# A change to a kernel

A Trainium2 kernel in Tile for eight cores. Each change is traced through the code before it is run; then its result is given, and at the end why.

## The inputs

The reference program's inputs, by name, type and shape, before any split over the cores:

~~~text
x: bfloat16 [128, 128, 256]
adj: bfloat16 [128, 128, 128]
L0_gnn_w_se: bfloat16 [3, 256]
L0_gnn_b_se: bfloat16 [3]
L0_gnn_conv1_w: bfloat16 [256, 256, 1]
L0_gnn_bn1_g: bfloat16 [256]
L0_gnn_bn1_b: bfloat16 [256]
L0_gnn_bn1_m: bfloat16 [256]
L0_gnn_bn1_v: bfloat16 [256]
L0_gnn_conv2_w: bfloat16 [256, 256, 17]
L0_gnn_bn2_g: bfloat16 [256]
L0_gnn_bn2_b: bfloat16 [256]
L0_gnn_bn2_m: bfloat16 [256]
L0_gnn_bn2_v: bfloat16 [256]
L0_gnn_w_msg: bfloat16 [256, 256]
L0_gnn_b_msg: bfloat16 [256]
L0_gnn_w_ih: bfloat16 [768, 512]
L0_gnn_b_ih: bfloat16 [768]
L0_gnn_w_hh: bfloat16 [768, 256]
L0_gnn_b_hh: bfloat16 [768]
L1_gnn_W1: bfloat16 [5, 256, 512]
L1_gnn_b1: bfloat16 [5, 512]
L1_gnn_W2: bfloat16 [5, 512, 256]
L1_gnn_b2: bfloat16 [5, 256]
L1_gnn_fusion_w: bfloat16 [5]
~~~

## The kernel

This version passes the check below. Parts that the changes do not touch are left out, as marked.

~~~python
import numpy as np
import ml_dtypes
import concourse.bass as bass
import concourse.tile as tile
from concourse import mybir
from concourse.replica_groups import get_cc_xor_peer_info
BF = mybir.dt.bfloat16
F32 = mybir.dt.float32
ALU = mybir.AluOpType
ACT = mybir.ActivationFunctionType
AX = mybir.AxisListType
RG = [list(range(8))]
EPS = 1e-5
GROUPS = [list(range(25)), list(range(9)), [0, 9, 10, 11, 12, 13, 14],
          [6, 7, 8, 12, 13, 14], [3, 4, 5, 9, 10, 11]]
GN = [25, 9, 7, 6, 6]
GOFF = [0, 100, 136, 164, 188, 212]
NC_ = 212
def input_shard_spec():
    ax = ("core_a", "core_b", "hbm")
    return {"x": (ax, None, None), "adj": (ax, None, None)}
def _tables():
# ... lines 23 to 36 left out
    t["eye32"] = np.tile(np.eye(32), (4, 1))
# ... lines 38 to 42 left out
    gid = np.array([g for g in range(1, 5) for _ in range(4 * GN[g])])
    g1[:112] = (gid[:, None] == gid[None, :])
    for g in range(1, 5):
        g1[111 + g] = gid == g
# ... lines 47 to 62 left out
def kernel(tc, ins, outs):
    nc = tc.nc
    x, adj, out = ins["x"], ins["adj"], outs[0]
    MM, TR = nc.tensor.matmul, nc.tensor.transpose
    tab_np, toff = _tables()
# ... lines 68 to 70 left out
    with st:
        P = st.enter_context(tc.sbuf_pool(name="persist", bufs=1))
        C_cm = tc.sbuf_pool(name="conv", bufs=1)
        pp = tp = st.enter_context(tc.psum_pool(name="pp", bufs=8))
        tab = P.tile([128, tab_np.shape[1]], BF, name="tab")
        nc.sync.dma_start(out=tab[:, 0:128], in_=tab_d[:, 0:128])
        def T(k):
            o, w = toff[k]
            return tab[:, o:o + w]
        ident = T("ident")
        C = st.enter_context(C_cm)
        C2 = st.enter_context(tc.sbuf_pool(name="conv2", bufs=1))
        CW = st.enter_context(tc.sbuf_pool(name="cwork", bufs=2))
        nat_cm = tc.sbuf_pool(name="nat", bufs=1)
        N = nat_cm.__enter__()
        xt = P.tile([128, 4, 4, 256], BF, name="xt")
        xr = x.rearrange("(j g) (c n) d -> j n (g c) d", g=4, n=32)
        for gh in range(2):
            for j in range(4):
                eng = nc.sync if j % 2 == 0 else nc.scalar
                eng.dma_start(out=xt[32 * j:32 * j + 32, 2 * gh:2 * gh + 2].rearrange("p g c d -> p (g c) d"),
                              in_=xr[j, :, 8 * gh:8 * gh + 8])
        c1_n = C2.tile([128, 2, 256], BF, name="c1_n", offset=25600)
        nc.scalar.dma_start(out=c1_n[:], in_=ins["L0_gnn_conv1_w"].rearrange("(a p) i k -> p a (i k)", p=128))
        c2_n = C2.tile([128, 2, 256, 17], BF, name="c2_n", offset=0)
        nc.scalar.dma_start(out=c2_n[:, 0], in_=ins["L0_gnn_conv2_w"][0:128])
        vecA = P.tile([14, 128], BF, name="vecA")
        vecB = P.tile([40, 128], BF, name="vecB")
        vro = {}
        r = 0
        for nm, w_, pat in (("L0_gnn_bn1_g", 2, "(a p) -> a p"), ("L0_gnn_bn1_b", 2, "(a p) -> a p"),
                            ("L0_gnn_bn1_m", 2, "(a p) -> a p"), ("L0_gnn_bn1_v", 2, "(a p) -> a p"),
                            ("L0_gnn_w_se", 6, "s (k p) -> (s k) p"),
# ... lines 104 to 107 left out
            vro[nm] = r
            src = ins[nm].rearrange(pat, p=128)
            if r < 14:
                nc.gpsimd.dma_start(out=vecA[r:r + w_, :], in_=src)
            else:
                nc.sync.dma_start(out=vecB[r - 14:r - 14 + w_, :], in_=src)
            r += w_
        adjP = P.tile([128, 4, 32], BF, name="adjP")
        ar = adj.rearrange("(j g) n m -> j n g m", g=4)
        for j in range(4):
            nc.sync.dma_start(out=adjP[32 * j:32 * j + 32], in_=ar[j, 0:32, :, 0:32])
        nc.sync.dma_start(out=tab[:, 128:], in_=tab_d[:, 128:])
        nc.sync.dma_start(out=c2_n[:, 1], in_=ins["L0_gnn_conv2_w"][128:256])
        wmsg_n = C2.tile([128, 2, 256], BF, name="wmsg_n", offset=26624)
        nc.sync.dma_start(out=wmsg_n[:], in_=ins["L0_gnn_w_msg"].rearrange("(a p) i -> p a i", p=128))
        msgb = N.tile([128, 256], BF, name="msgb")
        nc.sync.dma_start(out=msgb[:], in_=ins["L0_gnn_b_msg"].rearrange("(o d) -> o d", o=1).broadcast_to([128, 256]))
        bse = P.tile([128, 3], BF, name="bse")
        nc.sync.dma_start(out=bse[:], in_=ins["L0_gnn_b_se"].rearrange("(o d) -> o d", o=1).broadcast_to([128, 3]))
        adj_n = N.tile([128, 8, 2, 128], BF, name="adj_n")
        nc.sync.dma_start(out=adj_n[:], in_=adj.rearrange("b n m -> (b n m)").rearrange("(q p r m) -> p q r m", p=128, r=2, m=128))
        whh_n = N.tile([128, 6, 256], BF, name="whh_n")
        nc.sync.dma_start(out=whh_n[:], in_=ins["L0_gnn_w_hh"].rearrange("(a p) i -> p a i", p=128))
        wih_n = N.tile([128, 6, 512], BF, name="wih_n")
        nc.sync.dma_start(out=wih_n[:], in_=ins["L0_gnn_w_ih"].rearrange("(a p) i -> p a i", p=128))
        w1 = P.tile([128, 5, 2, 512], BF, name="w1")
        w2 = P.tile([128, 5, 4, 256], BF, name="w2")
        fw = P.tile([128, 5], BF, name="fw")
        nc.sync.dma_start(out=fw[:], in_=ins["L1_gnn_fusion_w"].rearrange("(o d) -> o d", o=1).broadcast_to([128, 5]))
        P1 = P.tile([128, 4, NC_], BF, name="P1")
        P2a = P.tile([128, 4, 100], BF, name="P2a")
        P2b = P.tile([128, 4, 112], BF, name="P2b")
        SA = P.tile([128, 4, 256], BF, name="SA")
        SB = P.tile([128, 4, 256], BF, name="SB")
        o_ones, o_g1 = toff["ones"][0], toff["g1"][0]
        b2d = ins["L1_gnn_b2"]
        nc.sync.dma_start(out=P2a[100:101], in_=tab_d[0:1, o_ones:o_ones + 100].unsqueeze(1).broadcast_to([1, 4, 100]))
        nc.sync.dma_start(out=P2b[112:116], in_=tab_d[112:116, o_g1:o_g1 + 112].unsqueeze(1).broadcast_to([4, 4, 112]))
        nc.sync.dma_start(out=SA[100:101], in_=b2d[0:1, :].unsqueeze(1).broadcast_to([1, 4, 256]))
        nc.sync.dma_start(out=SB[112:116], in_=b2d[1:5, :].unsqueeze(1).broadcast_to([4, 4, 256]))
        mhalf = P.tile([128, 20], F32, name="mhalf")
        nc.gpsimd.memset(mhalf[:], -0.5)
        def rsqrt_eps(dst, var, n, shape_tmp):
            t = P.tile([128, n], F32, name=shape_tmp)
            nc.vector.tensor_scalar(out=t[:], in0=var, scalar1=EPS, scalar2=None, op0=ALU.add)
            return nc.gpsimd.tensor_tensor(out=dst, in0=t[:], in1=mhalf[:, 0:n], op=ALU.pow)
        c1p = C.tile([128, 2, 16, 4, 36], BF, name="c1p")
        nc.vector.memset(c1p[:, :, :, :, 0:2], 0.0)
        nc.vector.memset(c1p[:, :, :, :, 34:36], 0.0)
        AL = N.tile([128, 16, 32], BF, name="AL")
        AR = N.tile([128, 16, 32], BF, name="AR")
# ... lines 159 to 162 left out
        flip = [0]
        def evac(dst, src):
            flip[0] ^= 1
            if flip[0]:
                nc.vector.tensor_copy(dst, src)
            else:
                nc.scalar.copy(dst, src)
        def wtrans_unit(nat, na, w, k0, kk, ev=evac):
            ps = pp.tile([128, kk, na * 128], BF, name="wps", tag="pp")
            for k in range(kk):
                for a in range(na):
                    TR(ps[:, k, 128 * a:128 * a + 128], nat[:, a, 128 * (k0 + k):128 * (k0 + k) + 128], ident)
            ev(w[:, k0:k0 + kk, :], ps[:])
        hT = P.tile([128, 2, 16, 128], BF, name="hT")
        st6 = P.tile([128, 16, 6], F32, name="st6")
        mv = P.tile([128, 16, 2], F32, name="mv")
        rstd = P.tile([128, 16], F32, name="rstd")
        nmr = P.tile([128, 16], F32, name="nmr")
        xn = C2.tile([128, 4, 4, 256], BF, name="xn", offset=17408)
        hTv = hT[:].rearrange("p k (h j e) (c n) -> p k h e j c n", h=2, e=2, n=32)
        c1T = P.tile([128, 2, 256], BF, name="c1T")
        wmT = P.tile([128, 2, 256], BF, name="wmT")
        vT = P.tile([128, 54], F32, name="vT")
        bni = P.tile([128, 4], F32, name="bni")
        bsc = P.tile([128, 4], F32, name="bsc")
        bbi = P.tile([128, 4], F32, name="bbi")
        brz = P.tile([128, 4], F32, name="brz")
        wse = P.tile([128, 3, 2], BF, name="wse")
# ... lines 191 to 194 left out
        c2T = C.tile([128, 2, 17, 256], BF, name="c2T")
        ET = mybir.EngineType
        rts = [P.tile([128, 4], F32, name=f"rt{g}") for g in range(4)]
        def ln_stats(g):
            gs = slice(4 * g, 4 * g + 4)
            for c in range(4):
                nc.vector.bn_stats(out=st6[:, 4 * g + c, :], in_=xt[:, g, c, :])
            for c in range(4):
                nc.vector.bn_aggr(out=mv[:, 4 * g + c, :], in_=st6[:, 4 * g + c, :])
            nc.vector.tensor_scalar(out=rts[g][:], in0=mv[:, gs, 1], scalar1=EPS, scalar2=None, op0=ALU.add)
            nc.gpsimd.tensor_tensor(out=rstd[:, gs], in0=rts[g][:], in1=mhalf[:, 0:4], op=ALU.pow)
            if g < 3:
                nc.vector.tensor_scalar(out=nmr[:, gs], in0=mv[:, gs, 0], scalar1=-1.0, scalar2=None, op0=ALU.mult)
                nc.gpsimd.tensor_tensor(out=nmr[:, gs], in0=nmr[:, gs], in1=rstd[:, gs], op=ALU.mult)
        def ln_apply(g):
            for c in range(4):
                i = 4 * g + c
                if g < 3:
                    nc.scalar.activation(out=xn[:, g, c, :], in_=xt[:, g, c, :], func=ACT.Relu, bias=nmr[:, i:i + 1],
                                         scale=rstd[:, i:i + 1])
                else:
                    nc.vector.tensor_scalar(out=xn[:, g, c, :], in0=xt[:, g, c, :], scalar1=mv[:, i, 0:1],
                                            scalar2=rstd[:, i:i + 1], op0=ALU.subtract, op1=ALU.mult)
        def ln_trans(g):
            ps = pp.tile([128, 2, 4, 128], BF, name="tps", tag="pp")
            for c in range(4):
                for k in range(2):
                    TR(ps[:, k, c, :], xn[:, g, c, 128 * k:128 * k + 128], ident)
            return ps
        def ln_evac(g, ps):
            for k in range(2):
                nc.vector.tensor_scalar(out=hTv[:, k, g // 2, g % 2], in0=ps[:, k].rearrange("p c (j n) -> p j c n", n=32),
                                        scalar1=0.0, scalar2=None, op0=ALU.max)
        def bn_pow(i):
            v = vro[("L0_gnn_bn1_v", "L0_gnn_bn2_v")[i]]
            rsqrt_eps(bni[:, 2 * i:2 * i + 2], vT[:, v:v + 2], 2, f"bnt{i}")
        def bn_consts(i):
            q = ("L0_gnn_bn1_", "L0_gnn_bn2_")[i]
            sl = slice(2 * i, 2 * i + 2)
            vv = lambda nm: vT[:, vro[q + nm]:vro[q + nm] + 2]
            nc.vector.tensor_mul(bsc[:, sl], bni[:, sl], vv("g"))
            nc.vector.tensor_mul(bbi[:, sl], bsc[:, sl], vv("m"))
            nc.vector.tensor_sub(bbi[:, sl], vv("b"), bbi[:, sl])
        def conv1_unit(m, h, jp):
            b0 = 8 * h + 4 * jp
            ps = pp.tile([128, 4, 128], F32, name="c1ps", tag="pp")
            for k in range(2):
                MM(ps[:], c1T[:, k, 128 * m:128 * m + 128], hT[:, k, b0:b0 + 4, :], start=k == 0, stop=k == 1)
            return nc.scalar.activation(out=c1p[:, m, b0:b0 + 4, :, 2:34].rearrange("p b f s -> p b s f"),
                                        in_=ps[:].rearrange("p b (s f) -> p b s f", f=4), func=ACT.Relu,
                                        bias=bbi[:, m:m + 1], scale=bsc[:, m:m + 1])
        c2u = [(k, t0) for k in range(2) for t0 in range(0, 17, 4)]
        def c2_unit(eng):
            k, t0 = c2u.pop(0)
            tn = min(4, 17 - t0)
            ps = pp.tile([128, tn, 256], BF, name="c2ps", tag="pp")
            for t in range(tn):
                for a in range(2):
                    TR(ps[:, t, 128 * a:128 * a + 128], c2_n[:, a, 128 * k:128 * k + 128, t0 + t], ident)
            if eng is nc.scalar:
                nc.scalar.copy(c2T[:, k, t0:t0 + tn, :], ps[:])
            else:
                nc.vector.tensor_copy(c2T[:, k, t0:t0 + tn, :], ps[:])
        with tc.manual_schedule(engines={ET.PE, ET.Pool, ET.DVE, ET.Activation}):
            ln_stats(0)
            wtrans_unit(c1_n, 2, c1T, 0, 2, nc.scalar.copy)
            ps = pp.tile([128, 64], BF, name="vps", tag="pp")
            TR(ps[:, 0:14], vecA[:], ident[0:14, 0:14])
            ln_stats(1)
            nc.vector.tensor_copy(vT[:, 0:14], ps[:, 0:14])
# ... lines 265 to 275 left out
            nc.vector.tensor_copy(wse[:], vT[:, vro["w_se"]:vro["w_se"] + 6].rearrange("p (s k) -> p s k", k=2))
            conv1_unit(0, 0, 0)
            pg2 = ln_trans(2)
            conv1_unit(0, 0, 1)
            ln_apply(3)
            ln_evac(2, pg2)
            pg3 = ln_trans(3)
            conv1_unit(1, 0, 0)
            conv1_unit(1, 0, 1)
            ln_evac(3, pg3)
            ps = pp.tile([128, 64], BF, name="vps", tag="pp")
            TR(ps[:, 0:40], vecB[:], ident[0:40, 0:40])
            nc.vector.tensor_copy(vT[:, 14:54], ps[:, 0:40])
            bn_pow(1)
        front = tc.manual_schedule(engines={ET.PE, ET.Pool, ET.DVE, ET.Activation})
        front.__enter__()
        msg = N.tile([128, 16, 256], BF, name="msg")
        def msg_unit(q):
            ps = pp.tile([128, 2, 256], F32, name="mps", tag="pp")
            for i in range(2):
                b = 2 * q + i
                for k in range(2):
                    MM(ps[:, i, :], hT[:, k, b, :], wmT[:, k, :], start=k == 0, stop=k == 1)
            mt = msg[:, 2 * q:2 * q + 2, :]
            nc.vector.tensor_tensor(out=mt, in0=ps[:], in1=msgb[:].unsqueeze(1).broadcast_to([128, 2, 256]), op=ALU.add)
            nc.scalar.activation(out=mt, in_=mt, func=ACT.Relu)
        def s_unit():
            sps = pp.tile([128, 16, 3], F32, name="sps", tag="pp")
            for b in range(16):
                for k in range(2):
                    MM(sps[:, b, :], hT[:, k, b, :], wse[:, :, k], start=k == 0, stop=k == 1)
            yield
            sf = N.tile([128, 16, 3], F32, name="sf")
            nc.vector.tensor_tensor(out=sf[:], in0=sps[:], in1=bse[:].unsqueeze(1).broadcast_to([128, 16, 3]), op=ALU.add)
            yield
            nc.vector.tensor_copy(AR[:, :, 0:3], sf[:])
            yield
            nc.vector.tensor_scalar_mul(AL[:, :, 0:3], AR[:, :, 0:3], 2.0)
            s2 = N.tile([128, 16, 3], F32, name="s2")
            nc.vector.tensor_mul(s2[:], AR[:, :, 0:3], AR[:, :, 0:3])
            yield
            sq = N.tile([128, 16], F32, name="sq")
            nc.vector.reduce_sum(out=sq[:], in_=s2[:], axis=AX.X)
            yield
            sqh = AR[:, :, 5]
            nc.vector.tensor_copy(sqh, sq[:])
            yield
            sql = N.tile([128, 16], F32, name="sql")
            nc.vector.tensor_sub(sql[:], sq[:], sqh)
            yield
            nc.vector.tensor_copy(AR[:, :, 6], sql[:])
            yield
            nc.vector.tensor_scalar_mul(AL[:, :, 3:5], AR[:, :, 5:7], -1.0)
            yield
        ALT = N.tile([128, 4, 128], BF, name="ALT")
        ART = N.tile([128, 4, 128], BF, name="ART")
        E = N.tile([128, 4, 4, 128], BF, name="E")
        At = N.tile([128, 16, 128], BF, name="At")
        nmpT = P.tile([128, 2, 16, 128], BF, name="nmpT")
        def al_unit():
            ps = pp.tile([128, 2, 4, 128], BF, name="aps", tag="pp")
            for q, src in enumerate((AL, AR)):
                for g in range(4):
                    TR(ps[:, q, g, :], src[:, 4 * g:4 * g + 4, :], ident)
            nc.vector.tensor_copy(ALT[:], ps[:, 0])
            nc.scalar.copy(ART[:], ps[:, 1])
        def dist_unit(j):
            ps = pp.tile([128, 4, 128], F32, name="eps", tag="pp")
            sl = slice(32 * j, 32 * j + 32)
            for g in range(4):
                MM(ps[:, g, :], ALT[sl, g, :], ART[sl, g, :], start=True, stop=True, tile_position=(32 * j, 0))
            nc.scalar.activation(out=E[:, :, j, :], in_=ps[:], func=ACT.Exp)
        last_at = [None]
        def adj_unit(h):
            ps = pp.tile([128, 4, 2, 128], BF, name="adps", tag="pp")
            for q in range(4):
                for r in range(2):
                    TR(ps[:, q, r, :], adj_n[:, 2 * q + h, r, :], ident)
            for r in range(2):
                last_at[0] = nc.vector.tensor_mul(
                    At[:, 8 * h:8 * h + 8, :].rearrange("p b (n r) -> p r b n", r=2)[:, r],
                    E[:, 2 * h:2 * h + 2].rearrange("p g j (n r) -> p r (g j) n", r=2)[:, r],
                    ps[:, :, r, :].rearrange("p q (b n) -> p q b n", b=2))
        def nmp_unit(q, k):
            ps = pp.tile([128, 4, 128], F32, name="nps", tag="pp")
            for i in range(4):
                b = 4 * q + i
                MM(ps[:, i, :], msg[:, b, 128 * k:128 * k + 128], At[:, b, :], start=True, stop=True)
            evac(nmpT[:, k, 4 * q:4 * q + 4, :], ps[:])
        wihT = P.tile([128, 4, 768], BF, name="wihT")
        whhT = P.tile([128, 2, 768], BF, name="whhT")
        sel = T("sel")
        adjE = N.tile([128, 4, 32], BF, name="adjE")
        t5 = N.tile([128, 5, 4, 32], BF, name="t5")
        deg = N.tile([128, 20], F32, name="deg")
        dz = N.tile([128, 20], F32, name="dz")
        dinv = N.tile([128, 20], F32, name="dinv")
        Bn = N.tile([128, 20, 32], BF, name="Bn")
        BD = N.tile([128, 20, 4, 32], BF, name="BD")
        nw1 = P.tile([128, 1], F32, name="nw1")
        fe = P.tile([128, 5], F32, name="fe")
        nw0 = fe[:, 0:1]
        def deg_unit():
            nc.vector.tensor_tensor(out=adjE[:], in0=adjP[:], in1=T("eye32").unsqueeze(1).broadcast_to([128, 4, 32]), op=ALU.add)
            nc.vector.tensor_tensor(out=t5[:], in0=adjE[:].unsqueeze(1).broadcast_to([128, 5, 4, 32]),
                                    in1=T("pmask").rearrange("p (a m) -> p a m", m=32).unsqueeze(2).broadcast_to([128, 5, 4, 32]),
                                    op=ALU.mult)
            nc.vector.reduce_sum(out=deg[:], in_=t5[:].rearrange("p a g m -> p (a g) m"), axis=AX.X)
            nc.vector.tensor_scalar(out=dz[:], in0=deg[:], scalar1=0.0, scalar2=None, op0=ALU.is_equal)
            nc.vector.tensor_add(deg[:], deg[:], dz[:])
            nc.gpsimd.tensor_tensor(out=dinv[:], in0=deg[:], in1=mhalf[:], op=ALU.pow)
        def bd_unit():
            with tc.issue_after(last_at[0].ins):
                nc.vector.tensor_scalar(out=dz[:], in0=dz[:], scalar1=-1.0, scalar2=1.0, op0=ALU.mult, op1=ALU.add)
                nc.vector.tensor_mul(dinv[:], dinv[:], dz[:])
                nc.vector.tensor_tensor(out=Bn[:], in0=t5[:].rearrange("p a g m -> p (a g) m"),
                                        in1=dinv[:].unsqueeze(2).broadcast_to([128, 20, 32]), op=ALU.mult)
                for j in range(4):
                    nc.vector.tensor_scalar(out=BD[:, :, j, :], in0=Bn[:], scalar1=T("bmask")[:, j:j + 1], scalar2=None, op0=ALU.mult)
                fmx = N.tile([128, 1], F32, name="fmx")
                nc.vector.reduce_max(out=fmx[:], in_=fw[:], axis=AX.X)
                nfm = N.tile([128, 1], F32, name="nfm")
                nc.vector.tensor_scalar_mul(nfm[:], fmx[:], -1.0)
                nc.scalar.activation(out=fe[:], in_=fw[:], func=ACT.Exp, bias=nfm[:, 0:1])
                fs = N.tile([128, 1], F32, name="fs")
                nc.vector.reduce_sum(out=fs[:], in_=fe[:], axis=AX.X)
                fr = N.tile([128, 1], F32, name="fr")
                nc.vector.reciprocal(fr[:], fs[:])
                nc.vector.tensor_scalar(out=fe[:], in0=fe[:], scalar1=fr[:, 0:1], scalar2=None, op0=ALU.mult)
                fi = N.tile([128, 5], F32, name="fi")
                nc.vector.tensor_mul(fi[:], fe[:], T("ind"))
                nc.vector.reduce_sum(out=nw1[:], in_=fi[:], axis=AX.X)
        def p1_unit(hf):
            dv3 = dinv[:].rearrange("p (a g) -> p a g", g=4)
            ps = pp.tile([128, 2, 256], F32, name="p1ps", tag="pp")
            for i in range(2):
                for a in range(5):
                    MM(ps[:, i, GOFF[a]:GOFF[a + 1]], BD[:, 4 * a + 2 * hf + i, :, :], sel[:, GOFF[a]:GOFF[a + 1]],
                       start=True, stop=True)
            for a in range(5):
                w_ = GOFF[a + 1] - GOFF[a]
                nc.vector.tensor_tensor(out=P1[:, 2 * hf:2 * hf + 2, GOFF[a]:GOFF[a + 1]], in0=ps[:, :, GOFF[a]:GOFF[a + 1]],
                                        in1=dv3[:, a, 2 * hf:2 * hf + 2].unsqueeze(2).broadcast_to([128, 2, w_]), op=ALU.mult)
        def p2_unit():
            ps = pp.tile([128, 4, 128], F32, name="p2ps", tag="pp")
            for g in range(4):
                MM(ps[0:100, g, 0:100], sel[:, 0:100], P1[:, g, 0:100], start=True, stop=True)
            nc.scalar.copy(P2a[0:100], ps[0:100, :, 0:100])
            ps = pp.tile([128, 4, 128], F32, name="p3ps", tag="pp")
            for g in range(4):
                MM(ps[0:112, g, 0:112], sel[:, 100:212], P1[:, g, 100:212], start=True, stop=True)
            nc.vector.tensor_tensor(out=P2b[0:112], in0=ps[0:112, :, 0:112],
                                    in1=T("g1")[0:112].unsqueeze(1).broadcast_to([112, 4, 112]), op=ALU.mult)
        xcT = P.tile([128, 2, 16, 128], BF, name="xcT")
        V, G = nc.vector, nc.gpsimd
        lo, hi = slice(0, 35), slice(1, 36)
        foff = {nm: 20480 + 2304 * i for i, nm in enumerate(
            ("E11", "E31", "E10", "E30", "F12", "F32", "F11", "F31", "F13", "F33"))}
        FT = {}
        def X(f, h):
            return c1p[:, :, 8 * h:8 * h + 8, f, :]
        def ftile(nm):
            if nm not in FT:
                FT[nm] = C2.tile([128, 2, 16, 36], BF, name=nm, offset=foff[nm])
            return FT[nm]
        def fsub(nm, h, a, b, w, eng):
            eng.tensor_tensor(out=ftile(nm)[:, :, 8 * h:8 * h + 8, 0:w], in0=a, in1=b, op=ALU.subtract)
        def fh(nm, h):
            return ftile(nm)[:, :, 8 * h:8 * h + 8, :]
        def f_e11(h): fsub("E11", h, X(2, h), X(3, h), 36, G)
        def f_e31(h): fsub("E31", h, X(0, h)[..., hi], X(3, h)[..., lo], 35, G)
        def f_e10(h): fsub("E10", h, X(0, h), X(1, h), 36, G)
        def f_e30(h): fsub("E30", h, X(2, h), X(1, h), 36, G)
        def f_12(h): fsub("F12", h, X(1, h)[..., lo], X(3, h)[..., lo], 35, V)
        def f_32(h): fsub("F32", h, X(1, h)[..., hi], X(3, h)[..., lo], 35, V)
        def f_11(h): fsub("F11", h, fh("E10", h)[..., lo], fh("E11", h)[..., lo], 35, V)
        def f_31(h): fsub("F31", h, fh("E10", h)[..., hi], fh("E11", h)[..., lo], 35, V)
        def f_13(h): fsub("F13", h, fh("E30", h)[..., lo], fh("E31", h)[..., lo], 35, V)
        def f_33(h): fsub("F33", h, fh("E30", h)[..., hi], fh("E31", h)[..., lo], 35, V)
        fname = {(1, 2): "F12", (3, 2): "F32", (2, 1): "E11", (1, 1): "F11", (3, 1): "F31", (2, 3): "E31",
                 (1, 3): "F13", (3, 3): "F33"}
        wt = c2T[:, :, 0:16, :].rearrange("p k (a t) o -> p t k a o", t=4)
        Wt = {(1, 1): wt[:, 0], (1, 3): wt[:, 1], (3, 1): wt[:, 2], (3, 3): wt[:, 3]}
        woff = {"w21": 0, "w23": 4096, "w22": 8192, "w12": 12288, "w32": 16384}
        def wadd(j, a, b, eng, ks=(0, 1)):
            nm = f"w{j[0]}{j[1]}"
            if j not in Wt:
                Wt[j] = C2.tile([128, 2, 4, 256], BF, name=nm, offset=woff[nm])[:]
            for k in ks:
                eng.tensor_tensor(out=Wt[j][:, k], in0=a[:, k], in1=b[:, k], op=ALU.add)
        def prod(h, j1, j0):
            ps = pp.tile([128, 2, 8, 32], F32, name="cps", tag="pp")
            hs = slice(8 * h, 8 * h + 8)
            for m in range(2):
                f = X(3, h) if (j1, j0) == (2, 2) else fh(fname[j1, j0], h)
                ops = [(Wt[j1, j0][:, k, a, 128 * m:128 * m + 128], f[:, k, :, a:a + 32])
                       for k in range(2) for a in range(4)]
                if j1 != 2 and j0 != 2:
                    q = (j1 - 1) + (j0 - 1) // 2
                    ops += [(c2T[:, k, 16, 128 * m:128 * m + 128], c1p[:, k, hs, q, 4:36]) for k in range(2)]
                for i, (l, r_) in enumerate(ops):
                    MM(ps[:, m], l, r_, start=i == 0, stop=i == len(ops) - 1)
            return ps
        def wtile(nm):
            return CW.tile([128, 2, 8, 32], F32, name=nm, bufs=1 if nm[0] == "w" else 2)
        hph = hT[:].rearrange("p k b (s f) -> p f k b s", f=4)
        xph = xcT[:].rearrange("p k b (s f) -> p f k b s", f=4)
        def conv2(h):
            hs = slice(8 * h, 8 * h + 8)
            def scaled_add(out, ps, t):
                for m in range(2):
                    V.scalar_tensor_tensor(out=out[:, m], in0=ps[:, m], scalar=bsc[:, 2 + m:3 + m], in1=t[:, m],
                                           op0=ALU.mult, op1=ALU.add)
            ps = prod(h, 2, 2)
            a22 = wtile("a22")
            for m in range(2):
                nc.scalar.activation(out=a22[:, m], in_=ps[:, m], func=ACT.Copy, scale=bsc[:, 2 + m:3 + m])
            yield
            ws = {}
            for j0 in (1, 3):
                q0 = (j0 - 1) // 2
                ps = prod(h, 2, j0)
                vq = wtile("vq")
                scaled_add(vq, ps, a22)
                for q1 in range(2):
                    ws[q1, q0] = wtile(f"w{q1}{q0}")
                    G.tensor_tensor(out=ws[q1, q0][:], in0=vq[:], in1=hph[:, 2 * q1 + q0, :, hs], op=ALU.add)
                yield
            for j1 in (1, 3):
                q1 = (j1 - 1) // 2
                ps = prod(h, j1, 2)
                for q0 in range(2):
                    scaled_add(ws[q1, q0], ps, ws[q1, q0])
                yield
                for j0 in (1, 3):
                    q0 = (j0 - 1) // 2
                    ps = prod(h, j1, j0)
                    y = ws[q1, q0]
                    scaled_add(y, ps, y)
                    for m in range(2):
                        nc.scalar.activation(out=xph[:, 2 * q1 + q0, m, hs], in_=y[:, m], func=ACT.Relu, bias=bbi[:, 2 + m:3 + m])
                    yield
        def run(gen, n=99):
            for _ in range(n):
                if next(gen, gen) is gen:
                    return
        def wsums(ks):
            wadd((2, 1), wt[:, 0], wt[:, 2], V, ks)
            wadd((2, 3), wt[:, 1], wt[:, 3], V, ks)
            wadd((2, 2), Wt[2, 1], Wt[2, 3], V, ks)
        sg = s_unit()
        run(sg, 1)
        f_e11(0)
        f_e31(0)
        c2_unit(nc.vector)
        run(sg, 2)
        conv1_unit(0, 1, 0)
        c2_unit(nc.vector)
        run(sg, 2)
        deg_unit()
        conv1_unit(0, 1, 1)
        c2_unit(nc.vector)
        run(sg, 1)
        bn_consts(1)
        run(sg, 1)
        conv1_unit(1, 1, 0)
        c2_unit(nc.scalar)
        run(sg, 1)
        conv1_unit(1, 1, 1)
        c2_unit(nc.vector)
        run(sg)
        wtrans_unit(wmsg_n, 2, wmT, 0, 2, nc.scalar.copy)
        c2_unit(nc.vector)
        c2_unit(nc.scalar)
        wsums((0,))
        c2_unit(nc.vector)
        c2_unit(nc.scalar)
        c2_unit(nc.vector)
        al_unit()
        nc.scalar.dma_start(out=w1[:], in_=ins["L1_gnn_W1"].rearrange("g (k p) e -> p g k e", p=128))
        nc.scalar.dma_start(out=w2[:], in_=ins["L1_gnn_W2"].rearrange("g (k p) e -> p g k e", p=128))
        wsums((1,))
        for j in range(4):
            dist_unit(j)
        wadd((1, 2), wt[:, 0], wt[:, 1], G)
        cA = conv2(0)
        run(cA, 1)
        front.__exit__(None, None, None)
        st.enter_context(tc.manual_schedule(engines={ET.PE, ET.Pool}))
        f_e10(0)
        f_12(0)
        nc.vector.tensor_add(brz[:], vT[:, vro["L0_gnn_b_ih"]:vro["L0_gnn_b_ih"] + 4],
                             vT[:, vro["L0_gnn_b_hh"]:vro["L0_gnn_b_hh"] + 4])
        adj_unit(0)
        msg_unit(0)
        run(cA, 1)
        msg_unit(1)
        msg_unit(2)
        msg_unit(3)
        run(cA, 1)
        f_e30(0)
        f_32(0)
        f_11(0)
        adj_unit(1)
        wadd((3, 2), wt[:, 2], wt[:, 3], G)
        for k in range(2):
            wtrans_unit(whh_n, 6, whhT, k, 1)
        run(cA, 1)
        bd_unit()
        f_13(0)
        for k in range(2):
            wtrans_unit(wih_n, 6, wihT, k, 1)
        run(cA, 1)
        f_31(0)
        for k in range(2, 4):
            wtrans_unit(wih_n, 6, wihT, k, 1)
        for k in range(2):
            nmp_unit(0, k)
        run(cA, 1)
        f_33(0)
        f_e11(1)
        f_e31(1)
        for k in range(2):
            nmp_unit(1, k)
        msg_unit(4)
        run(cA, 1)
        p1_unit(0)
        msg_unit(5)
        f_e10(1)
        f_e30(1)
        run(cA, 1)
        msg_unit(6)
        msg_unit(7)
        p1_unit(1)
        f_12(1)
        f_32(1)
        run(cA)
        for q in range(2, 4):
            for k in range(2):
                nmp_unit(q, k)
        p2_unit()
        for f in (f_11, f_13, f_31, f_33):
            f(1)
        nat_cm.__exit__(None, None, None)
        W = tc.sbuf_pool(name="work", bufs=2, reuse_waits="tile")
        W = st.enter_context(W)
        L = st.enter_context(tc.sbuf_pool(name="late", bufs=1, reuse_waits="tile"))
        D = st.enter_context(tc.tile_pool(name="obuf", bufs=1, space=bass.MemoryType.DRAM))
        pieces = [(0, 1, 1), (0, 0, 1), (0, 2, 1), (0, 3, 1), (1, 1, 1), (1, 0, 1), (1, 2, 1), (1, 3, 1)]
        obs = [D.tile([32, 2 * n, 32, 256], BF, name=f"ob{i}") for i, (h, c, n) in enumerate(pieces)]
# ... lines 626 to 628 left out
        def gather_out(i, fin):
            h, c, n = pieces[i]
            ob = obs[i]
            for arm in tc.SwitchCoreId([ET.Pool, ET.SP], n=128):
                r = arm.logical % 8
                if r:
                    peer = get_cc_xor_peer_info(arm.logical, r, node_id_4=arm.node_id_4)
                    cc.remote_dma(ob[4 * r:4 * r + 4].rearrange("j e n d -> j n e d"), fin,
                                  remote_sem=cc.sems[i], pid=peer.peer_pid, routing_id=peer.peer_routing_id,
                                  dma_engine_mask=peer.peer_dma_mask)
                else:
                    cc.wait_entry_barrier(synchronizes=[ob[:]])
                    for e in range(2):
                        for q in range(n):
                            c_ = c + q
                            nc.sync.dma_start(out=own[:, 2 * h + e, 32 * c_:32 * c_ + 32], in_=fin[:, e * n + q, :])
                    cnt = sum(get_cc_xor_peer_info(arm.logical + q, q, node_id_4=arm.node_id_4).peer_dma_mask.bit_count()
                              for q in range(1, 8))
                    cc.wait_inc(cc.sems[i], cnt, acquire=[ob[:]])
                    nc.sync.dma_start(out=ov[4:, 2 * h:2 * h + 2, 32 * c:32 * (c + n)].rearrange("q g n d -> q g (n d)"),
                                      in_=ob[4:].rearrange("q (g e) n d -> q g (e n d)", g=2))
        oTs = {}
        def gates(h, c, n, m):
            hs = slice(8 * h, 8 * h + 8)
            ns = slice(32 * c, 32 * (c + n))
            if m == 0:
                oTs[h, c] = W.tile([128, 2, 2, n, 4, 32], BF, name=f"oT{n}")
            oT = oTs[h, c]
            rhs = [xcT[:, 0, hs, ns], xcT[:, 1, hs, ns], nmpT[:, 0, hs, ns], nmpT[:, 1, hs, ns]]
            hh = [hT[:, 0, hs, ns], hT[:, 1, hs, ns]]
            def gate(off, ih, wh):
                ps = pp.tile([128, 8, 32 * n], F32, name="gps", tag="pp")
                o = off + 128 * m
                ops = []
                if wh:
                    ops += [(whhT[:, k, o:o + 128], hh[k]) for k in range(2)]
                if ih:
                    ops += [(wihT[:, k, o:o + 128], rhs[k]) for k in (2, 3, 0, 1)]
                for q, (l, r_) in enumerate(ops):
                    MM(ps[:], l, r_, start=q == 0, stop=q == len(ops) - 1)
                return ps
            w_ = lambda nm, dt: W.tile([128, 8, 32 * n], dt, name=f"{nm}{n}")
            pr = gate(0, True, True)
            rr = w_("rr", BF)
            nc.scalar.activation(out=rr[:], in_=pr[:], func=ACT.Sigmoid, bias=brz[:, m:m + 1])
            yield
            pn = gate(512, False, True)
            t1 = w_("t1", F32)
            nc.vector.scalar_tensor_tensor(out=t1[:], in0=pn[:], scalar=bhn[:, m:m + 1], in1=rr[:],
                                           op0=ALU.add, op1=ALU.mult)
            yield
            pi = gate(512, True, False)
            nc.vector.tensor_add(t1[:], pi[:], t1[:])
            nn = w_("nn", BF)
            nc.scalar.activation(out=nn[:], in_=t1[:], func=ACT.Tanh, bias=bin_[:, m:m + 1])
            dd = w_("dd", BF)
            nc.vector.tensor_sub(dd[:], hh[m], nn[:])
# ... lines 686 to 695 left out
        def finish(h, c, n):
            oT = oTs[h, c]
            ps = pp.tile([128, 2, n, 256], BF, name="ops", tag="pp")
# ... lines 699 to 703 left out
            if c == 0:
                x1s[h] = L.tile([128, 2, 256], F32, name="x1f")
                nc.vector.tensor_add(x1s[h][:], ps[:, :, 0], xt[:, 2 * h:2 * h + 2, 0])
                q0 = 1
            if n > q0:
                fin = W.tile([128, 2, n - q0, 256], BF, name=f"fin{n - q0}")
                nc.vector.tensor_add(fin[:], ps[:, :, q0:], xt[:, 2 * h:2 * h + 2, c + q0:c + n])
                return fin[:].rearrange("p e q d -> p (e q) d")
        def l1(h):
            x1f = x1s[h]
            gs = [2 * h, 2 * h + 1]
            s6 = L.tile([128, 2, 6], F32, name="s6")
            m2 = L.tile([128, 2, 2], F32, name="m2")
            rs = L.tile([128, 2], F32, name="rs")
# ... lines 718 to 721 left out
            nm = L.tile([128, 2], F32, name="nm")
            nc.vector.scalar_tensor_tensor(out=nm[:], in0=m2[:, :, 0], scalar=-1.0, in1=rs[:], op0=ALU.mult, op1=ALU.mult)
            h2 = L.tile([128, 2, 256], BF, name="h2")
# ... lines 725 to 728 left out
            hm = L.tile([128, 2, 2, NC_], BF, name="hm")
            H1 = L.tile([128, 4, 2, NC_], BF, name="H1")
            S2T = L.tile([128, 2, 2, NC_], BF, name="S2T")
            for k in range(2):
                ps = pp.tile([128, 2, NC_], F32, name="hmps", tag="pp")
# ... lines 734 to 737 left out
            for a in range(5):
                w_ = GOFF[a + 1] - GOFF[a]
                cs = slice(GOFF[a], GOFF[a + 1])
                for em in range(4):
                    ps = pp.tile([128, 2, w_], F32, name="h1ps", tag="pp")
# ... lines 743 to 752 left out
            for a in range(5):
                w_ = GOFF[a + 1] - GOFF[a]
                cs = slice(GOFF[a], GOFF[a + 1])
                ps = pp.tile([128, 2, 2, w_], F32, name="s2ps", tag="pp")
# ... lines 757 to 761 left out
            fin0 = L.tile([128, 2, 256], BF, name="fin0")
            x1s[h, "fin"] = fin0
            ra, rb = {}, {}
            def trans(e):
                g = gs[e]
                ps = pp.tile([128, 2, 256], BF, name="stps", tag="pp")
                for k in range(2):
                    TR(ps[0:100, 0, 128 * k:128 * k + 128], S2T[:, k, e, 0:100], ident)
                    TR(ps[0:112, 1, 128 * k:128 * k + 128], S2T[:, k, e, 100:212], ident)
                nc.vector.tensor_copy(SA[0:100, g, :], ps[0:100, 0])
                nc.scalar.copy(SB[0:112, g, :], ps[0:112, 1])
            def mix(e):
                g = gs[e]
                p2 = pp.tile([128, 2, 256], F32, name="m2ps", tag="pp")
                MM(p2[0:100, 0, :], P2a[0:101, g, :], SA[0:101, g, :], start=True, stop=True)
                MM(p2[0:112, 1, :], P2b[0:116, g, :], SB[0:116, g, :], start=True, stop=True)
                ra[e] = L.tile([128, 256], BF, name=f"ra{e}")
                rb[e] = L.tile([128, 256], BF, name=f"rb{e}")
                nc.scalar.activation(out=ra[e][0:100], in_=p2[0:100, 0, :], func=ACT.Relu, scale=nw0[0:100])
                nc.vector.tensor_scalar(out=rb[e][0:112], in0=p2[0:112, 1, :], scalar1=nw1[0:112], scalar2=0.0,
                                        op0=ALU.mult, op1=ALU.max)
            def scat(e):
                p3 = pp.tile([128, 256], F32, name="scps", tag="pp")
                MM(p3[:], T("scat0")[0:100, :], ra[e][0:100], start=True, stop=False)
                MM(p3[:], T("scat1")[0:112, :], rb[e][0:112], start=False, stop=True)
                nc.vector.tensor_add(fin0[:, e, :], p3[:], x1f[:, e, :])
# ... lines 788 to 797 left out
        def send(h, c, fin):
            gather_out(idx[h, c], fin)
# ... lines 800 to 876 left out
~~~

## The check

Each version is built for the chip and then run in the instruction-level simulator with its race detector on. The run must end, and the outputs must be finite and agree with the reference within bounds. A version can fail by a data race, a semaphore race, a deadlock, NaN or inf, wrong values, a read of memory that it has not written, or a refusal by the build. The simulator fills memory that was never written with NaN and refuses most reads of bytes that still belong to an earlier tile. Tile gives a tile its slot at its first write; tiles of one tag take their slots in the order in which the code first writes them, while other ready work may be reordered; a deadlock over slots is found when the kernel is built.

## Change 1, to the kernel above

~~~diff
--- before.py
+++ after.py
@@ -94,6 +94,7 @@
         nc.scalar.dma_start(out=c1_n[:], in_=ins["L0_gnn_conv1_w"].rearrange("(a p) i k -> p a (i k)", p=128))
         c2_n = C2.tile([128, 2, 256, 17], BF, name="c2_n", offset=0)
         nc.scalar.dma_start(out=c2_n[:, 0], in_=ins["L0_gnn_conv2_w"][0:128])
+        nc.sync.dma_start(out=c2_n[:, 1], in_=ins["L0_gnn_conv2_w"][128:256])
         vecA = P.tile([14, 128], BF, name="vecA")
         vecB = P.tile([40, 128], BF, name="vecB")
         vro = {}
@@ -117,7 +118,6 @@
         for j in range(4):
             nc.sync.dma_start(out=adjP[32 * j:32 * j + 32], in_=ar[j, 0:32, :, 0:32])
         nc.sync.dma_start(out=tab[:, 128:], in_=tab_d[:, 128:])
-        nc.sync.dma_start(out=c2_n[:, 1], in_=ins["L0_gnn_conv2_w"][128:256])
         wmsg_n = C2.tile([128, 2, 256], BF, name="wmsg_n", offset=26624)
         nc.sync.dma_start(out=wmsg_n[:], in_=ins["L0_gnn_w_msg"].rearrange("(a p) i -> p a i", p=128))
         msgb = N.tile([128, 256], BF, name="msgb")
@@ -243,18 +243,17 @@
             return nc.scalar.activation(out=c1p[:, m, b0:b0 + 4, :, 2:34].rearrange("p b f s -> p b s f"),
                                         in_=ps[:].rearrange("p b (s f) -> p b s f", f=4), func=ACT.Relu,
                                         bias=bbi[:, m:m + 1], scale=bsc[:, m:m + 1])
-        c2u = [(k, t0) for k in range(2) for t0 in range(0, 17, 4)]
-        def c2_unit(eng):
-            k, t0 = c2u.pop(0)
-            tn = min(4, 17 - t0)
-            ps = pp.tile([128, tn, 256], BF, name="c2ps", tag="pp")
-            for t in range(tn):
+        def c2_unit(eng, k, r):
+            ps = pp.tile([128, 4 if r < 4 else 2, 256], BF, name="c2ps", tag="pp")
+            for t in range(4 if r < 4 else 2):
                 for a in range(2):
-                    TR(ps[:, t, 128 * a:128 * a + 128], c2_n[:, a, 128 * k:128 * k + 128, t0 + t], ident)
+                    kk, tap = (k, r + 4 * t) if r < 4 else (t, 16)
+                    TR(ps[:, t, 128 * a:128 * a + 128], c2_n[:, a, 128 * kk:128 * kk + 128, tap], ident)
+            dst = c2T[:, k, r:16:4, :] if r < 4 else c2T[:, :, 16, :]
             if eng is nc.scalar:
-                nc.scalar.copy(c2T[:, k, t0:t0 + tn, :], ps[:])
+                nc.scalar.copy(dst, ps[:])
             else:
-                nc.vector.tensor_copy(c2T[:, k, t0:t0 + tn, :], ps[:])
+                nc.vector.tensor_copy(dst, ps[:])
         with tc.manual_schedule(engines={ET.PE, ET.Pool, ET.DVE, ET.Activation}):
             ln_stats(0)
             wtrans_unit(c1_n, 2, c1T, 0, 2, nc.scalar.copy)
@@ -430,7 +429,7 @@
         V, G = nc.vector, nc.gpsimd
         lo, hi = slice(0, 35), slice(1, 36)
         foff = {nm: 20480 + 2304 * i for i, nm in enumerate(
-            ("E11", "E31", "E10", "E30", "F12", "F32", "F11", "F31", "F13", "F33"))}
+            ("E11", "E31", "F12", "F32", "E10", "E30", "F11", "F31", "F13", "F33"))}
         FT = {}
         def X(f, h):
             return c1p[:, :, 8 * h:8 * h + 8, f, :]
@@ -442,9 +441,9 @@
             eng.tensor_tensor(out=ftile(nm)[:, :, 8 * h:8 * h + 8, 0:w], in0=a, in1=b, op=ALU.subtract)
         def fh(nm, h):
             return ftile(nm)[:, :, 8 * h:8 * h + 8, :]
-        def f_e11(h): fsub("E11", h, X(2, h), X(3, h), 36, G)
+        def f_e11(h): fsub("E11", h, X(2, h), X(3, h), 36, G if h else V)
         def f_e31(h): fsub("E31", h, X(0, h)[..., hi], X(3, h)[..., lo], 35, G)
-        def f_e10(h): fsub("E10", h, X(0, h), X(1, h), 36, G)
+        def f_e10(h): fsub("E10", h, X(0, h), X(1, h), 36, G if h else V)
         def f_e30(h): fsub("E30", h, X(2, h), X(1, h), 36, G)
         def f_12(h): fsub("F12", h, X(1, h)[..., lo], X(3, h)[..., lo], 35, V)
         def f_32(h): fsub("F32", h, X(1, h)[..., hi], X(3, h)[..., lo], 35, V)
@@ -486,34 +485,51 @@
                 for m in range(2):
                     V.scalar_tensor_tensor(out=out[:, m], in0=ps[:, m], scalar=bsc[:, 2 + m:3 + m], in1=t[:, m],
                                            op0=ALU.mult, op1=ALU.add)
+            ws = {}
+            if h == 0:
+                for j1, j0 in ((1, 1), (3, 1), (1, 3), (3, 3)):
+                    q1, q0 = (j1 - 1) // 2, (j0 - 1) // 2
+                    ps = prod(h, j1, j0)
+                    ws[q1, q0] = wtile(f"w{q1}{q0}")
+                    scaled_add(ws[q1, q0], ps, hph[:, 2 * q1 + q0, :, hs])
+                    yield
             ps = prod(h, 2, 2)
             a22 = wtile("a22")
             for m in range(2):
                 nc.scalar.activation(out=a22[:, m], in_=ps[:, m], func=ACT.Copy, scale=bsc[:, 2 + m:3 + m])
             yield
-            ws = {}
             for j0 in (1, 3):
                 q0 = (j0 - 1) // 2
                 ps = prod(h, 2, j0)
                 vq = wtile("vq")
                 scaled_add(vq, ps, a22)
                 for q1 in range(2):
+                    if h == 0:
+                        y = ws[q1, q0]
+                        G.tensor_tensor(out=y[:], in0=vq[:], in1=y[:], op=ALU.add)
+                        continue
                     ws[q1, q0] = wtile(f"w{q1}{q0}")
                     G.tensor_tensor(out=ws[q1, q0][:], in0=vq[:], in1=hph[:, 2 * q1 + q0, :, hs], op=ALU.add)
                 yield
             for j1 in (1, 3):
                 q1 = (j1 - 1) // 2
                 ps = prod(h, j1, 2)
+                def relu(q0):
+                    for m in range(2):
+                        nc.scalar.activation(out=xph[:, 2 * q1 + q0, m, hs], in_=ws[q1, q0][:, m], func=ACT.Relu,
+                                             bias=bbi[:, 2 + m:3 + m])
                 for q0 in range(2):
                     scaled_add(ws[q1, q0], ps, ws[q1, q0])
+                    if h == 0:
+                        relu(q0)
                 yield
+                if h == 0:
+                    continue
                 for j0 in (1, 3):
                     q0 = (j0 - 1) // 2
                     ps = prod(h, j1, j0)
-                    y = ws[q1, q0]
-                    scaled_add(y, ps, y)
-                    for m in range(2):
-                        nc.scalar.activation(out=xph[:, 2 * q1 + q0, m, hs], in_=y[:, m], func=ACT.Relu, bias=bbi[:, 2 + m:3 + m])
+                    scaled_add(ws[q1, q0], ps, ws[q1, q0])
+                    relu(q0)
                     yield
         def run(gen, n=99):
             for _ in range(n):
@@ -524,92 +540,88 @@
             wadd((2, 3), wt[:, 1], wt[:, 3], V, ks)
             wadd((2, 2), Wt[2, 1], Wt[2, 3], V, ks)
         sg = s_unit()
+        cA = conv2(0)
+        last = [None]
+        c2_unit(nc.vector, 0, 0)
+        c2_unit(nc.scalar, 1, 0)
+        c2_unit(nc.vector, 0, 4)
+        f_e10(0)
+        f_e11(0)
+        f_11(0)
         run(sg, 1)
-        f_e11(0)
+        conv1_unit(0, 1, 0)
+        c2_unit(nc.vector, 0, 2)
+        f_31(0)
         f_e31(0)
-        c2_unit(nc.vector)
-        run(sg, 2)
-        conv1_unit(0, 1, 0)
-        c2_unit(nc.vector)
-        run(sg, 2)
-        deg_unit()
+        run(cA, 1)
+        c2_unit(nc.scalar, 1, 2)
         conv1_unit(0, 1, 1)
-        c2_unit(nc.vector)
-        run(sg, 1)
         bn_consts(1)
-        run(sg, 1)
+        f_e30(0)
+        run(cA, 1)
+        c2_unit(nc.vector, 0, 1)
+        f_13(0)
         conv1_unit(1, 1, 0)
-        c2_unit(nc.scalar)
-        run(sg, 1)
+        c2_unit(nc.scalar, 1, 1)
+        run(sg, 3)
         conv1_unit(1, 1, 1)
-        c2_unit(nc.vector)
+        run(cA, 1)
+        f_33(0)
+        c2_unit(nc.vector, 0, 3)
+        run(sg, 3)
+        c2_unit(nc.scalar, 1, 3)
+        wadd((1, 2), wt[:, 0], wt[:, 1], G)
+        run(cA, 1)
+        wsums((0,))
+        wtrans_unit(wmsg_n, 2, wmT, 0, 2, nc.scalar.copy)
         run(sg)
-        wtrans_unit(wmsg_n, 2, wmT, 0, 2, nc.scalar.copy)
-        c2_unit(nc.vector)
-        c2_unit(nc.scalar)
-        wsums((0,))
-        c2_unit(nc.vector)
-        c2_unit(nc.scalar)
-        c2_unit(nc.vector)
+        wsums((1,))
         al_unit()
         nc.scalar.dma_start(out=w1[:], in_=ins["L1_gnn_W1"].rearrange("g (k p) e -> p g k e", p=128))
         nc.scalar.dma_start(out=w2[:], in_=ins["L1_gnn_W2"].rearrange("g (k p) e -> p g k e", p=128))
-        wsums((1,))
-        for j in range(4):
-            dist_unit(j)
-        wadd((1, 2), wt[:, 0], wt[:, 1], G)
-        cA = conv2(0)
+        for q in range(2):
+            msg_unit(q)
         run(cA, 1)
         front.__exit__(None, None, None)
         st.enter_context(tc.manual_schedule(engines={ET.PE, ET.Pool}))
-        f_e10(0)
-        f_12(0)
         nc.vector.tensor_add(brz[:], vT[:, vro["L0_gnn_b_ih"]:vro["L0_gnn_b_ih"] + 4],
                              vT[:, vro["L0_gnn_b_hh"]:vro["L0_gnn_b_hh"] + 4])
-        adj_unit(0)
-        msg_unit(0)
+        for j in range(4):
+            dist_unit(j)
+        for k in range(2):
+            wtrans_unit(whh_n, 6, whhT, k, 1)
+        deg_unit()
         run(cA, 1)
-        msg_unit(1)
         msg_unit(2)
         msg_unit(3)
+        adj_unit(0)
+        wadd((3, 2), wt[:, 2], wt[:, 3], G)
         run(cA, 1)
-        f_e30(0)
+        for k in range(2):
+            wtrans_unit(wih_n, 6, wihT, k, 1)
+        f_12(0)
         f_32(0)
-        f_11(0)
         adj_unit(1)
-        wadd((3, 2), wt[:, 2], wt[:, 3], G)
         for k in range(2):
-            wtrans_unit(whh_n, 6, whhT, k, 1)
+            nmp_unit(0, k)
         run(cA, 1)
         bd_unit()
-        f_13(0)
-        for k in range(2):
-            wtrans_unit(wih_n, 6, wihT, k, 1)
-        run(cA, 1)
-        f_31(0)
+        f_e11(1)
+        f_e31(1)
         for k in range(2, 4):
             wtrans_unit(wih_n, 6, wihT, k, 1)
         for k in range(2):
-            nmp_unit(0, k)
-        run(cA, 1)
-        f_33(0)
-        f_e11(1)
-        f_e31(1)
-        for k in range(2):
             nmp_unit(1, k)
-        msg_unit(4)
-        run(cA, 1)
-        p1_unit(0)
-        msg_unit(5)
+        run(cA)
         f_e10(1)
         f_e30(1)
-        run(cA, 1)
-        msg_unit(6)
-        msg_unit(7)
-        p1_unit(1)
         f_12(1)
         f_32(1)
-        run(cA)
+        for q in range(4, 8):
+            msg_unit(q)
+            if q == 5:
+                p1_unit(0)
+        p1_unit(1)
         for q in range(2, 4):
             for k in range(2):
                 nmp_unit(q, k)
~~~

### Trace

1. Hunks in order.
 - `c2_n[:, 1]` load moves earlier on the sync queue; same bytes.
 - `c2_unit` takes (eng, k, r). PSUM tile of tag "pp" is [128, 4 or 2, 256] BF; destination is `c2T[:, k, r:16:4, :]` or `c2T[:, :, 16, :]`.
 - `foff` is permuted: F12, F32 take the third and fourth places, E10, E30 the fifth and sixth.
 - `f_e11(0)` and `f_e10(0)` move to VectorE.
 - `conv2(0)` now does four corner products first, into w tiles, then (2,2), (2,1), (2,3), (1,2), (3,2), with Relu at the end.
 - The main sequence is reordered: `cA` starts much earlier, ahead of `bn_consts(1)`; the runs of `sg`, `wadd`, `msg_unit` and others move.

2. The moved load. Every `c2_unit` reads `c2_n` on both `a` halves, and both loads are written before the first unit in code order. Tile orders the transposes behind the loads, so nothing changes but timing.

3. `c2_unit` indices. For r=0, t runs 0..3 and taps are 0, 4, 8, 12, landing in `r:16:4`, which is 0, 4, 8, 12. For r=3 the taps are 3, 7, 11, 15. For r=4, `kk` is t and the tap is 16, so `ps[:, t]` is k=t, matching `c2T[:, :, 16, :]` of shape [128, 2, 256]. The calls are (0,0), (1,0), (0,4), (0,2), (1,2), (0,1), (1,1), (0,3), (1,3): all 34 taps are filled once. The PSUM tile is 4×256×2 = 2048 bytes, one bank. The copies out are VectorE or ScalarE, both legal readers of PSUM.

4. Do the fixed offsets in C2 clash? `c2_n` is 0..17408, `xn` 17408..25600, `c1_n` 25600..26624, `wmsg_n` 26624..27648. E11 is 20480..22784, E31 22784..25088, F12 25088..27392, F32 27392..29696, E10 from 29696. E10, E30 and the four corner F tiles lie beyond 27648, so their early writes touch no live weight. F12 and F32 overlap `wmsg_n`, but `f_12(0)` and `f_32(0)` come after `wtrans_unit(wmsg_n, ...)`. E11 and E31 overlap `xn`, whose last reader `ln_trans(3)` is in the earlier block. Closed by that order.

5. Do the w weight tiles overwrite live `c2_n`? `wadd((1, 2), ...)` first writes `w12` at 12288..16384, after `c2_unit(nc.scalar, 1, 3)`, the last reader. `wsums` follows later still, and `w32` comes after `front` exits. No overlap in code order.

6. Operands of the four corner products. Trip 1 is `prod(0, 1, 1)`: F11 comes from E10 and E11, both written just before; weights `wt[:, 0]` need units (0,0) and (1,0), done; tap 16 done; `c1p` half 0 comes from the `conv1_unit(m, 0, jp)` calls of the earlier block. Trip 2 needs F31 and units (0,2), (1,2), done. Trip 3 needs F13 (from E30, E31) and units (0,1), (1,1), done. Trip 4 needs F33 and units (0,3), (1,3), done. The convolution operands are all in place.

7. The evacuation of trip 1. `scaled_add(ws[q1, q0], ps, hph[:, 2 * q1 + q0, :, hs])` runs before the first `yield`, and its instruction is `V.scalar_tensor_tensor(out=out[:, m], in0=ps[:, m], scalar=bsc[:, 2 + m:3 + m], ...)`. It reads `bsc` columns 2 and 3. Who writes them? `bn_consts(i)` writes `bsc[:, sl]` with `sl = slice(2 * i, 2 * i + 2)`, so only i=1 writes 2:4. The new sequence is `f_e31(0)`, `run(cA, 1)`, `c2_unit(nc.scalar, 1, 2)`, `conv1_unit(0, 1, 1)`, `bn_consts(1)`. The read therefore precedes the write in the code.

8. Could an unprinted line have written them? Lines 265 to 275 lie before `nc.vector.tensor_copy(vT[:, 14:54], ps[:, 0:40])` and `bn_pow(1)`. The first 14 rows are bn1 (8) and `w_se` (6), so the bn2 vectors arrive in `vT[:, 14:54]` only with that copy, and `bni[:, 2:4]` only with `bn_pow(1)`. A useful `bn_consts(1)` cannot stand in the left-out lines, and the printed call is kept as the one for i=1. Columns 0:2 are written for conv1 earlier, so the tile has its slot, but 2:4 hold no data.

9. Could scheduling rescue it? Both instructions are on VectorE inside `front`, a manual schedule covering `ET.DVE`, so the read keeps its place. Tile derives dependencies from traced order, so the later write becomes a write-after-read that waits for the read. The scalar is fill, NaN, and the two instructions of trip 1 use it on every partition. It is therefore no race, since the pair is ordered, only in the wrong direction. The old code called `bn_consts(1)` well before `cA` began.

10. Slots of tag "pp". After `sps` come conv1, c2, prod, c2, conv1, prod, c2, conv1, c2: nine tiles before the `sf` add. Even if slots were taken in rotation, the eighth (`conv1_unit(1, 1, 0)`) would wait for the `sf` add on VectorE; nothing that VectorE does before that add, `f_13` included, depends on that matmul. No cycle arises.

11. The remaining trips. The generator for h=0 yields 4+1+2+2 = 9 times. The fifth needs Wt(2,2) from `wsums`, called; the sixth and seventh use E11 and E31; the eighth uses F12 and w12, and the last uses F32 and w32, all written before. `f_e11` on VectorE reads and writes SBUF, which is legal. The GpSimd add of `vq` into `y` touches SBUF only. `at` order holds: `dist_unit` precedes `adj_unit`, and `bd_unit` follows `adj_unit(1)`.

12. Weighing. Steps 7 to 9 give a fault on every schedule: the first corner's `scaled_add` takes `bsc[:, 2:4]` before any instruction has written it. The other moves closed. The forecast is a failure as a read of never-written memory, with the NaN that follows (E) as the near alternative name for the same event.

Verdict before the run: it reads memory that it has not written, or goes out of bounds (chance of passing: 4 in 100).

### Result

The version read memory that it had not written, or went out of bounds.

~~~text
concourse.bass_interp.WorkerFailure: Worker process crashed during simulation: 1 (exit code 1), 2 (exit code 1), 3 (exit code 1), 4 (exit code 1), 5 (exit code 1), 6 (exit code 1), 7 (exit code 1), 8 (exit code 1)
Worker 1 raised RuntimeError: Attempt to read data for sbuf tensor bsc_194 (id: 41) accessed memory that's uninitialized
(The other workers' errors are in this exception's `raised`, and on stderr.)
~~~

## Why change 1 failed

Another version passed the same check. Against the failing version:

~~~diff
--- before.py
+++ after.py
@@ -548,6 +548,7 @@
         f_e10(0)
         f_e11(0)
         f_11(0)
+        bn_consts(1)
         run(sg, 1)
         conv1_unit(0, 1, 0)
         c2_unit(nc.vector, 0, 2)
@@ -556,7 +557,6 @@
         run(cA, 1)
         c2_unit(nc.scalar, 1, 2)
         conv1_unit(0, 1, 1)
-        bn_consts(1)
         f_e30(0)
         run(cA, 1)
         c2_unit(nc.vector, 0, 1)
~~~

The message names `bsc` as read while uninitialized. `scaled_add` reads `scalar=bsc[:, 2 + m:3 + m]`, and the printed writer of columns 2:4 is `bn_consts(1)` through `sl = slice(2 * i, 2 * i + 2)`.

The change puts the corner products first in `conv2(0)`, each calling `scaled_add` before its `yield`. Its first `run(cA, 1)` stands before `conv1_unit(0, 1, 1)` and `bn_consts(1)`. VectorE is inside `manual_schedule`, so the read keeps its place ahead of the write. Tile's dependencies follow traced order: a later write becomes write-after-read, never the missing producer. That rule comes from the code order and Tile's access tracking; the message confirms the empty read.

Both hunks of the repair are one move: `bn_consts(1)` now follows `f_11(0)`, ahead of the first `run(cA, 1)`. `bn_pow(1)` and the copy into `vT[:, 14:54]` stand earlier still, so its inputs exist. This cures the fault.

In the original kernel `bn_consts(1)` stood well before `cA = conv2(0)` and its first `run`, which protected the same `scaled_add` lines. A chip would be harmed too: its VectorE would multiply the first corner's partial sums by whatever bytes lay in those columns, with no error (not run).

The trace in hindsight. The forecast was right. Step 7 decided it, setting the `scaled_add` read of `bsc[:, 2 + m:3 + m]` before `bn_consts(1)`; step 8 closed the escape through the left-out lines 265 to 275, by inference from the printed `vT[:, 14:54]` copy, and the result bears it out.

Step 10's count holds: after `sps` the code allocates conv1, c2, prod, c2, conv1, prod, c2, conv1, c2, nine tiles before the `sf` add, and the eighth of these, `conv1_unit(1, 1, 0)`, is the one that would reuse the slot of `sps` among eight taken in rotation. The passing version keeps this tile order, and its build settles the slot doubt there.

To carry over. When a change starts a generator earlier or moves a scaling step ahead inside it, find the writer of the exact columns each per-partition scalar reads and check that it is traced before the first `run` that reaches that read.
